# A change to a kernel

A Trainium2 kernel in Tile for eight cores. Each change is traced through the code before it is run; then its result is given, and at the end why.

## The inputs

From the reference program:

~~~python
kernel_name = 'mk_hybrid_d1_jaxref_r8_0e3858'
~~~

The reference program's inputs, by name, type and shape, before any split over the cores:

~~~text
L0_attn_a_hidden_states: bfloat16 [4, 1024, 128]
L0_attn_a_Wq: bfloat16 [128, 128]
L0_attn_a_bq: bfloat16 [128]
L0_attn_a_Wk: bfloat16 [128, 128]
L0_attn_a_bk: bfloat16 [128]
L0_attn_a_Wv: bfloat16 [128, 128]
L0_attn_a_bv: bfloat16 [128]
L0_attn_a_Wo: bfloat16 [128, 128]
L0_attn_a_bo: bfloat16 [128]
L0_attn_b_Wq: bfloat16 [128, 128]
L0_attn_b_bq: bfloat16 [128]
L0_attn_b_Wk: bfloat16 [128, 128]
L0_attn_b_bk: bfloat16 [128]
L0_attn_b_Wv: bfloat16 [128, 128]
L0_attn_b_bv: bfloat16 [128]
L0_attn_b_Wo: bfloat16 [128, 128]
L0_attn_b_bo: bfloat16 [128]
L0_ffn_gate_w: bfloat16 [32, 128]
L0_ffn_gate_bias: bfloat16 [32]
L0_ffn_expert_gate: bfloat16 [32, 64, 128]
L0_ffn_expert_up: bfloat16 [32, 64, 128]
L0_ffn_expert_down: bfloat16 [32, 128, 64]
L0_ffn_shared_gate: bfloat16 [128, 128]
L0_ffn_shared_up: bfloat16 [128, 128]
L0_ffn_shared_down: bfloat16 [128, 128]
~~~

## The kernel

This version passes the check below.

~~~python
from contextlib import ExitStack
import numpy as np
import ml_dtypes
import concourse.bass as bass
import concourse.tile as tile
from concourse import mybir
from concourse.libnrt import (
    PhysicalAddress,
    get_dma_mask_from_physical,
    logical_to_physical_core_id,
)
from concourse.kernels.custom_comms.operand import DstId, remote_transfer
F32 = mybir.dt.float32
F32R = mybir.dt.float32r
BF16 = mybir.dt.bfloat16
F16 = mybir.dt.float16
I32 = mybir.dt.int32
ACT = mybir.ActivationFunctionType
ALU = mybir.AluOpType
AX = mybir.AxisListType
NC = 8
S, E = 1024, 128
OWN = 512
LH, RH = 25, 9
NK = LH + OWN + RH
QB = 86
NB = 6
SCALE = 8.0 ** -0.5
NEG = -1e30
def input_shard_spec():
    return {"L0_attn_a_hidden_states": (("core_a", "core_b"), None, None)}
def _block(b):
    nq = min(QB, OWN - QB * b)
    return nq, nq + LH + RH
def _mask_table():
    m = np.zeros((2, QB, NB, 128), np.float32)
    for hf in range(2):
        for b in range(NB):
            nq, nk = _block(b)
            i = hf * OWN + QB * b + np.arange(nq)[:, None]
            j = hf * OWN + QB * b - LH + np.arange(nk)[None, :]
            cs = i // 10 * 10
            ce = np.minimum(cs + 10, S)
            ok = ((j >= cs) & (j < ce)) | ((j >= i - 25) & (j < cs))
            ok &= (j >= 0) & (j < S)
            m[hf, :nq, b, :nk] = np.where(ok, 0.0, NEG)
    return m.reshape(2, QB, NB * 128).astype(ml_dtypes.bfloat16)
def _const_f32():
    c = np.zeros((128, 132), np.float32)
    c[:, :128] = np.eye(128)
    for j in range(4):
        c[:, 128 + j] = (np.arange(128) // 8) % 4 == j
    return c
def _selector():
    m = np.zeros((32, 16, 128), np.float16)
    for pr in range(16):
        m[2 * pr, pr, 0:64] = 1
        m[2 * pr + 1, pr, 64:128] = 1
    return m.reshape(32, 16 * 128)
def kernel(tc, ins, outs):
    nc = tc.nc
    out = outs[0]
    g = lambda k: ins["L0_" + k]
    V, A, P, T = nc.vector, nc.scalar, nc.gpsimd, nc.tensor
    pid = nc.partition_id()
    hf = pid % 2
    x_in = g("attn_a_hidden_states")
    mask_d = nc.inline_tensor(_mask_table(), name="mask_tab")
    sel_d = nc.inline_tensor(_selector(), name="selector")
    cf_d = nc.inline_tensor(_const_f32(), name="const_f32")
    with (
        nc.allow_low_precision(reason="fp16/bf16 operands with fp32 accumulation"),
        nc.allow_non_contiguous_dma(reason="small bias loads"),
        tc.tile_pool(name="const", bufs=1) as cp,
        tc.tile_pool(name="work", bufs=2) as wp,
        tc.tile_pool(name="big", bufs=1) as bp,
        tc.tile_pool(name="rot3", bufs=3) as rp,
        tc.tile_pool(name="epool", bufs=5) as ep,
        tc.tile_pool(name="dram", bufs=2, space=bass.MemoryType.DRAM) as dp,
        tc.tile_pool(name="ps_s", bufs=3, space=bass.MemoryType.PSUM) as pss,
        tc.tile_pool(name="ps_m", bufs=1, space=bass.MemoryType.PSUM) as psm,
        tc.tile_pool(name="ps_a", bufs=1, space=bass.MemoryType.PSUM) as psa,
        ExitStack() as ctx,
    ):
        xs = bp.tile([128, OWN], F16, name="xs")
        xr = bp.tile([128, OWN], F16, name="xr")
        gas = [bp.tile([128, 8, 2, E], BF16, name=f"ga{hx}") for hx in range(2)]
        ctx.enter_context(tc.manual_schedule())
        xo = cp.tile([128, 4, E], BF16, name="xo")
        nc.sync.dma_start(
            out=xo[:].rearrange("p (h t) e -> p h (t e)", h=2),
            in_=x_in[0, bass.ds(hf * OWN, OWN), :].rearrange("(h p t) e -> p h (t e)", h=2, t=2))
        xh = cp.tile([LH + RH, E], BF16, name="xh")
        cf = cp.tile([128, 132], F32, name="cf")
        nc.scalar.dma_start(out=cf[:], in_=cf_d[:, :])
        nc.scalar.dma_start(out=xh[:], in_=x_in[0, OWN - LH:OWN + RH, :])
        ident = cf[:, 0:128]
        hms = cf[:, 128:132]
        nhalf = cp.tile([128, 8], F32, name="nhalf")
        V.memset(nhalf[:], -0.5)
        idb = cp.tile([128, 128], BF16, name="idb")
        wT, wn = {}, {}
        small = ("attn_a_Wk", "attn_a_Wv", "attn_a_Wq", "attn_a_Wo",
                 "ffn_gate_w", "ffn_shared_gate", "ffn_shared_up", "ffn_shared_down",
                 "attn_b_Wq", "attn_b_Wk", "attn_b_Wv", "attn_b_Wo")
        def load_w(eng, k):
            w = cp.tile([g(k).shape[0], 128], BF16, name=k + "_n")
            eng.dma_start(out=w[:], in_=g(k)[:, :])
            wn[k] = w
        load_w(nc.gpsimd, small[0])
        load_w(nc.scalar, small[1])
        load_w(nc.gpsimd, small[2])
        mk = cp.tile([QB, NB, 128], BF16, name="mk")
        nc.scalar.dma_start(
            out=mk[:],
            in_=mask_d[bass.ds(hf, 1), :, :].rearrange("o q (b k) -> (o q) b k", b=NB))
        bcol_b = cp.tile([128, 4], BF16, name="bcol_b")
        bcols = ("attn_a_bq", "attn_a_bv", "attn_b_bq", "attn_b_bk")
        nc.sync.dma_start(out=bcol_b[:, 0:1], in_=g(bcols[0])[:].unsqueeze(1))
        brow = cp.tile([128, 3, 128], BF16, name="brow")
        brows = ("attn_a_bo", "attn_b_bo", "attn_b_bv")
        dperm = dp.tile([16, 128, 2, 64], BF16, name="dperm")
        for s in range(2):
            nc.sync.dma_start(
                out=dperm[:, :, s], in_=g("ffn_expert_down").rearrange("(e s) h i -> s e h i", s=2)[s])
        egT = cp.tile([128, 16, 128], BF16, name="egT")
        nc.sync.dma_start_transpose(
            egT[:].rearrange("p e i -> p (e i)"), g("ffn_expert_gate").rearrange("e i h -> (e i) h"))
        euT = cp.tile([128, 16, 128], BF16, name="euT")
        nc.sync.dma_start_transpose(
            euT[:].rearrange("p e i -> p (e i)"), g("ffn_expert_up").rearrange("e i h -> (e i) h"))
        edT = cp.tile([128, 16, 128], BF16, name="edT")
        nc.sync.dma_start_transpose(
            edT[:].rearrange("p e h -> p (e h)"), dperm[:].rearrange("e h s i -> (e h) (s i)"))
        gb_b = cp.tile([128, 32], BF16, name="gb_b")
        sel = cp.tile([32, 16, 128], F16, name="sel_w")
        def late_loads():
            load_w(nc.gpsimd, small[3])
            nc.gpsimd.dma_start(out=bcol_b[:, 1:2], in_=g(bcols[1])[:].unsqueeze(1))
            nc.gpsimd.dma_start(out=brow[:, 0], in_=g(brows[0])[:].unsqueeze(0).to_broadcast([128, 128]))
            for k in small[4:]:
                load_w(nc.gpsimd, k)
            for i, k in list(enumerate(brows))[1:]:
                nc.gpsimd.dma_start(out=brow[:, i], in_=g(k)[:].unsqueeze(0).to_broadcast([128, 128]))
            nc.gpsimd.dma_start(out=gb_b[:], in_=g("ffn_gate_bias")[:].unsqueeze(0).to_broadcast([128, 32]))
            nc.gpsimd.dma_start(out=sel[:].rearrange("e p k -> e (p k)"), in_=sel_d[:, :])
            for i in range(2, 4):
                nc.gpsimd.dma_start(out=bcol_b[:, i:i + 1], in_=g(bcols[i])[:].unsqueeze(1))
        def transpose_w(keys, dts):
            ps = psm.tile([128, 512], F32, name="m")
            pb = ps[:].bitcast(BF16)
            for i, k in enumerate(keys):
                n = g(k).shape[0]
                T.transpose(pb[:, 128 * i:128 * i + n], wn[k][:], idb[:n, :n])
            for i, (k, dt) in enumerate(zip(keys, dts)):
                n = g(k).shape[0]
                w = cp.tile([128, n], dt, name=k)
                V.tensor_copy(w[:], pb[:, 128 * i:128 * i + n])
                wT[k] = w
        def ln_stats(src, n, t):
            st = wp.tile([128, 4, 6], F32, name="ln_st")
            mv = wp.tile([128, 4, 2], F32, name="ln_mv", bufs=4)
            for i in range(t):
                V.bn_stats(st[:n, i], src[:n, i])
            for i in range(t):
                V.bn_aggr(mv[:n, i], st[:n, i])
            rr = wp.tile([128, 4], F32, name="ln_rr", bufs=4)
            P.tensor_scalar(rr[:n, :t], mv[:n, :t, 1], 1e-5, 1.0, ALU.add, ALU.mult)
            P.tensor_tensor(rr[:n, :t], rr[:n, :t], nhalf[:n, :t], ALU.pow)
            return mv, rr
        def ln_apply(dst, src, n, t, mvrr):
            mv, rr = mvrr
            for i in range(t):
                V.tensor_scalar(dst[:n, i], src[:n, i], mv[:n, i, 0:1], rr[:n, i:i + 1],
                                ALU.subtract, ALU.mult)
        def small_ps():
            return psm.tile([128, 512], F32, name="m")
        def slot_ps():
            return pss.tile([128, 2, 512], F32, name="s")[:, 0]
        def moe_pre(xin, hx, bank=small_ps):
            src = xin[:, 2 * hx:2 * hx + 2]
            st = ln_stats(src, 128, 2)
            yield
            xl = wp.tile([128, 2, E], F32, name="xl_m")
            ln_apply(xl, src, 128, 2, st)
            ps = bank()
            for t in range(2):
                T.transpose(ps[:, 128 * t:128 * t + 128], xl[:, t], ident)
            xT32 = wp.tile([128, 256], F32, name="xT32")
            V.tensor_copy(xT32[:], ps[:, 0:256])
            xT16 = wp.tile([128, 256], F16, name="xT16")
            A.copy(xT16[:], ps[:, 0:256])
            yield xT16
            pl = bank()
            for t in range(2):
                T.matmul(pl[:, 32 * t:32 * t + 32], lhsT=xT32[:, 128 * t:128 * t + 128], rhs=gw[:],
                         start=True, stop=True, skip_group_check=True)
            th = wp.tile([128, 2, 32], F32, name="th")
            A.activation(th[:].rearrange("p t e -> p (t e)"), pl[:, 0:64], ACT.Tanh, scale=0.5)
            yield
            ch = wp.tile([128, 2, 32], F32, name="ch")
            V.scalar_tensor_tensor(out=ch[:], in0=th[:], scalar=0.5,
                                   in1=gbh[:].unsqueeze(1).to_broadcast([128, 2, 32]), op0=ALU.mult, op1=ALU.add)
            sco = wp.tile([128, 2, 32], F32, name="sco")
            P.tensor_scalar(sco[:], th[:], 0.5, 0.5, ALU.mult, ALU.add)
            mx = wp.tile([128, 2, 4, 8], F32, name="mx")
            for t in range(2):
                for gr in range(4):
                    V.max(mx[:, t, gr], ch[:, t, 8 * gr:8 * gr + 8])
            gs = wp.tile([128, 2, 8], F32, name="gs")
            V.memset(gs[:], -3e38)
            yield
            V.tensor_tensor(gs[:, :, 0:4].unsqueeze(3), mx[:, :, :, 0:1], mx[:, :, :, 1:2], ALU.add)
            gm = wp.tile([128, 2, 8], F32, name="gm")
            for t in range(2):
                V.max(gm[:, t], gs[:, t])
            gsel = wp.tile([128, 2, 4], F32, name="gsel")
            V.tensor_tensor(gsel[:], gs[:, :, 0:4], gm[:, :, 1:2].to_broadcast([128, 2, 4]), ALU.is_ge)
            mkd = wp.tile([128, 2, 32], F32, name="mkd")
            V.tensor_tensor(mkd[:].rearrange("p t (g e) -> p (t g) e", g=4),
                            ch[:].rearrange("p t (g e) -> p (t g) e", g=4),
                            gsel[:].rearrange("p t g -> p (t g)").unsqueeze(2).to_broadcast([128, 8, 8]),
                            ALU.mult)
            m8 = wp.tile([128, 2, 8], F32, name="m8")
            rep = wp.tile([128, 2, 32], F32, name="rep")
            for t in range(2):
                V.max(m8[:, t], mkd[:, t])
            for t in range(2):
                V.match_replace(rep[:, t], m8[:, t], mkd[:, t], -1e30)
            wk = wp.tile([128, 2, 32], F32, name="wk")
            sm = wp.tile([128, 2], F32, name="sm")
            for t in range(2):
                V.scalar_tensor_tensor(out=wk[:, t], in0=rep[:, t], scalar=-1e29, in1=sco[:, t],
                                       op0=ALU.is_lt, op1=ALU.mult, accum_out=sm[:, t:t + 1])
            V.tensor_scalar(sm[:], sm[:], 1e-20, 0.4, ALU.add, ALU.mult)
            V.reciprocal(sm[:], sm[:])
            for t in range(2):
                V.tensor_scalar(wk[:, t], wk[:, t], sm[:, t:t + 1], None, ALU.mult)
            yield
            pw = bank()
            for t in range(2):
                T.transpose(pw[0:32, 128 * t:128 * t + 128], wk[:, t], ident)
            wTs = wp.tile([32, 256], F16, name="wTs")
            V.tensor_copy(wTs[:], pw[0:32, 0:256])
            yield src, xT16, wTs
        def last(gen):
            for r in gen:
                pass
            return r
        def moe_hidden():
            return (wp.tile([128, 17, 256], F16, name="H"), wp.tile([128, 16, 256], F16, name="wB"))
        def w_dma(wTs, wB):
            wd = dp.tile([32, 256], F16, name="wd")
            nc.sync.dma_start(out=wd[:], in_=wTs[:])
            for s in range(2):
                nc.sync.dma_start(
                    out=wB[64 * s:64 * s + 64],
                    in_=wd[:].rearrange("(e s) t -> s e t", s=2)[s].unsqueeze(0).to_broadcast([64, 16, 256]))
        def w_pe(wTs, wB, k):
            sc = pss.tile([128, 2, 512], F32, name="s")
            for i in range(4):
                T.matmul(sc[:, i // 2, 256 * (i % 2):256 * (i % 2) + 256], lhsT=sel[:, 4 * k + i], rhs=wTs[:],
                         start=True, stop=True, skip_group_check=True)
            A.copy(wB[:, 4 * k:4 * k + 4].rearrange("p a b -> p (a b)"), sc[:].rearrange("p a b -> p (a b)"))
        def slot_mm(xT16, pp, evac):
            sc = pss.tile([128, 2, 512], F32, name="s")
            n = 2 if pp < 8 else 1
            for kk, (we, ws) in enumerate(((egT, sgT), (euT, suT))):
                for i in range(n):
                    lhsT = we[:, 2 * pp + i] if pp < 8 else ws[:]
                    T.matmul(sc[:, kk, 256 * i:256 * i + 256], lhsT=lhsT, rhs=xT16[:],
                             start=True, stop=True, skip_group_check=True)
            a = wp.tile([128, 512], F16, name="silu", bufs=6)
            A.activation(a[:, 0:256 * n], sc[:, 0, 0:256 * n], ACT.Silu)
            up = sc[:, 1, 0:256 * n]
            if evac:
                ub = wp.tile([128, 512], F16, name="up", bufs=6)
                A.copy(ub[:, 0:256 * n], up)
                up = ub[:, 0:256 * n]
            return a[:, 0:256 * n], up
        def slot_hu(H, pp, au):
            hp = H[:, 2 * pp:2 * pp + au[0].shape[1] // 256].rearrange("p a b -> p (a b)")
            V.tensor_tensor(hp, *au, ALU.mult)
        def moe_mul(eng, H, wB, pp):
            hp = H[:, 2 * pp:2 * pp + 2].rearrange("p a b -> p (a b)")
            eng.tensor_tensor(hp, hp, wB[:, 2 * pp:2 * pp + 2].rearrange("p a b -> p (a b)"), ALU.mult)
        def moe_down(H, acc, prs):
            for pr in prs:
                for t in range(2):
                    T.matmul(acc[:, 128 * t:128 * t + 128], lhsT=H[:, pr, 128 * t:128 * t + 128],
                             rhs=(edT[:, pr] if pr < 16 else sdT[:]),
                             start=(pr == 16 and t == 0), stop=(pr == 15), skip_group_check=True)
        def moe_out(dst, acc, src):
            V.tensor_tensor(dst[:].rearrange("p t e -> p (t e)"), acc[:, 0:256],
                            src.rearrange("p t e -> p (t e)"), ALU.add)
        def step(gen, n=1):
            for _ in range(n):
                r = next(gen, None)
            return r
        xlh = bp.tile([128, 1, E], F32, name="xl_h")
        xl = bp.tile([128, 4, E], F32, name="xl_a")
        st = ln_stats(xo, 128, 4)
        sth = ln_stats(xh[:].unsqueeze(1), LH + RH, 1)
        late_loads()
        V.tensor_copy(idb[:], ident)
        bcol = cp.tile([128, 4], F32, name="bcol")
        bqs = cp.tile([128, 1], F32, name="bqs")
        gbh = cp.tile([128, 32], F32, name="gbh")
        V.tensor_copy(bcol[:, 0:1], bcol_b[:, 0:1])
        transpose_w(small[0:3], [F32] * 3)
        ln_apply(xl, xo, 128, 4, st)
        ln_apply(xlh, xh[:].unsqueeze(1), LH + RH, 1, sth)
        xT = bp.tile([128, NK], F32, name="xT_a")
        pt = pss.tile([128, 2, 512], F32, name="s")
        for t in range(4):
            T.transpose(pt[:, 0, 128 * t:128 * t + 128], xl[:, t], ident)
        T.transpose(pt[:, 1, 0:LH + RH], xlh[:LH + RH, 0], ident[:LH + RH, :LH + RH])
        V.tensor_copy(xT[:, LH:LH + OWN].rearrange("f (h p t) -> f h t p", h=2, t=2),
                      pt[:, 0].rearrange("f (h t p) -> f h t p", h=2, t=2))
        A.copy(xT[:, 0:LH], pt[:, 1, 0:LH])
        A.copy(xT[:, LH + OWN:], pt[:, 1, LH:LH + RH])
        kT = bp.tile([128, NK], F32, name="kT_a")
        pk = pss.tile([128, 2, 512], F32, name="s")
        T.matmul(pk[:, 0], lhsT=wT["attn_a_Wk"][:], rhs=xT[:, 0:512], start=True, stop=True)
        T.matmul(pk[:, 1, 0:NK - 512], lhsT=wT["attn_a_Wk"][:], rhs=xT[:, 512:], start=True, stop=True)
        A.copy(kT[:, 0:512], pk[:, 0])
        A.copy(kT[:, 512:], pk[:, 1, 0:NK - 512])
        qm = bp.tile([128, 4, OWN], F32, name="qm_a")
        pq = pss.tile([128, 2, 512], F32, name="s")
        T.matmul(pq[:, 0], lhsT=wT["attn_a_Wq"][:], rhs=xT[:, LH:LH + OWN], start=True, stop=True)
        q32 = bp.tile([128, OWN], F32, name="q32_a")
        V.tensor_scalar(q32[:], pq[:, 0], bcol[:, 0:1], SCALE, ALU.add, ALU.mult)
        for j in range(4):
            V.tensor_scalar(qm[:, j], q32[:], hms[:, j:j + 1], None, ALU.mult)
        vb = bp.tile([128, NB, 16, 10], F32R, name="vb_a")
        on = cp.tile([128, NB, 16, 2], F32, name="ones_a")
        vp = bp.tile([128, 8, 4, 160], F16, name="vp")
        P.memset(vp[:].rearrange("p a b c -> p (a b c)"), 0.0)
        V.memset(on[:].rearrange("p b h d -> p (b h d)"), 1.0)
        V.tensor_copy(vb[:, :, :, 8:10], on[:])
        pv = pss.tile([128, 2, 512], F32, name="s")
        for b in range(NB):
            nq, nk = _block(b)
            T.matmul(pv[:nk, b // 4, 128 * (b % 4):128 * (b % 4) + 128], lhsT=xT[:, QB * b:QB * b + nk],
                     rhs=wT["attn_a_Wv"][:], start=True, stop=True, skip_group_check=True)
        for b0, b1, i in ((0, 4, 0), (4, 5, 1), (5, 6, 1)):
            nk = _block(b0)[1]
            c0 = 128 * (b0 % 4)
            V.tensor_copy(vb[:nk, b0:b1, :, 0:8].rearrange("p b h d -> p (b h) d"),
                          pv[:nk, i, c0:c0 + 128 * (b1 - b0)].rearrange("p (h d) -> p h d", d=8))
        oT = bp.tile([128, OWN], F32, name="oT_a")
        pes, os_ = {}, {}
        def a_qk(b):
            nq, nk = _block(b)
            q0 = QB * b
            pes[b] = wp.tile([128, 4, 4 * QB], F32R, name="pe")
            sc = [pss.tile([128, 2, 512], F32, name="s") for _ in range(2)]
            for j in range(4):
                for gg in range(4):
                    T.matmul(sc[gg // 2][:nk, gg % 2, j * nq:(j + 1) * nq],
                             lhsT=kT[32 * gg:32 * gg + 32, q0:q0 + nk],
                             rhs=qm[32 * gg:32 * gg + 32, j, q0:q0 + nq],
                             start=(j == 0), stop=False, skip_group_check=True)
            for gg in range(4):
                T.matmul(sc[gg // 2][:nk, gg % 2, 0:4 * nq], lhsT=mk[:nq, b, 0:nk],
                         rhs=idb[:nq, 0:nq].unsqueeze(1).to_broadcast([nq, 4, nq]),
                         start=False, stop=True, skip_group_check=True)
            for gp in range(2):
                A.activation(pes[b][:nk, 2 * gp:2 * gp + 2, 0:4 * nq], sc[gp][:nk, :, 0:4 * nq], ACT.Exp)
        def a_pv(b):
            nq, nk = _block(b)
            acc = psa.tile([128, 512], F32, name="a")
            for h in range(16):
                hw = min(16, h + 8)
                T.matmul(acc[:nq, h * 10:hw * 10],
                         lhsT=pes[b][:nk, h // 4, (h % 4) * nq:(h % 4 + 1) * nq],
                         rhs=vb[:nk, b, h:hw, :].rearrange("p h d -> p (h d)"),
                         start=True, stop=True, skip_group_check=True)
            av = acc[:nq, 0:160].rearrange("p (h d) -> p h d", d=10)
            rc = wp.tile([128, 16, 1], F32, name="rc")
            V.reciprocal(rc[:nq], av[:, :, 8:9])
            os_[b] = wp.tile([128, 16, 8], F32, name="o_a")
            V.tensor_tensor(os_[b][:nq], av[:, :, 0:8], rc[:nq].to_broadcast([nq, 16, 8]), ALU.mult)
        def a_tr(b):
            nq, nk = _block(b)
            pt = psm.tile([128, 512], F32, name="m")
            T.transpose(pt[:, 0:nq], os_[b][:nq].rearrange("p h d -> p (h d)"), ident[:nq, :nq])
            V.tensor_scalar(oT[:, QB * b:QB * b + nq], pt[:, 0:nq], bcol[:, 1:2], None, ALU.add)
        x1 = bp.tile([128, 4, E], F32, name="x1")
        def a_wo(hx):
            ps = psm.tile([128, 512], F32, name="m")
            for t in range(2):
                lhsT = oT[:].rearrange("f (h p t) -> f h t p", h=2, t=2)[:, hx, t]
                T.matmul(ps[:, 128 * t:128 * t + 128], lhsT=lhsT, rhs=wT["attn_a_Wo"][:],
                         start=True, stop=True, skip_group_check=True)
            V.tensor_tensor(x1[:, 2 * hx:2 * hx + 2].rearrange("p t e -> p (t e)"), ps[:, 0:256],
                            xb[:, 2 * hx:2 * hx + 2].rearrange("p t e -> p (t e)"), ALU.add)
        a_qk(0)
        transpose_w(small[3:4], [F32])
        a_qk(1)
        a_pv(0)
        xb = bp.tile([128, 4, E], F32, name="xb")
        P.tensor_tensor(xb[:], xo[:], brow[:, 0:1].to_broadcast([128, 4, 128]), ALU.add)
        for b in range(2, NB):
            a_qk(b)
            if b == 2:
                V.tensor_copy(bcol[:, 1:4], bcol_b[:, 1:4])
                V.tensor_scalar(bqs[:], bcol[:, 2:3], SCALE, None, ALU.mult)
                V.tensor_scalar(gbh[:], gb_b[:], 0.5, None, ALU.add)
            a_tr(b - 2)
            a_pv(b - 1)
            if b == 3:
                transpose_w(small[4:], [F32] + [BF16] * 6 + [F32])
                sgT, suT, sdT, gw = (wT["ffn_" + k] for k in ("shared_gate", "shared_up", "shared_down", "gate_w"))
            if b == 4:
                a_wo(0)
                p0 = moe_pre(x1, 0)
                step(p0)
        a_tr(NB - 2)
        xT0 = step(p0)
        a_pv(NB - 1)
        step(p0, 2)
        a_tr(NB - 1)
        a_wo(1)
        cc = ctx.enter_context(tc.collective(
            replica_groups=[list(range(NC))], sems=3, shared_outs=[xr[:], gas[0][:], gas[1][:]]))
        x2 = bp.tile([128, 4, E], F32, name="x2")
        x2b = bp.tile([128, 4, E], F32, name="x2b")
        qb = bp.tile([128, 4, OWN], F16, name="qm_b")
        kb = bp.tile([128, 2, OWN], F16, name="kT_b")
        def b_v(si, t0, n, ps):
            V.tensor_tensor(
                vp[:, 4 * si + t0:4 * si + t0 + n].rearrange("p t g (j c) -> p t (g j) c", c=40)[:, :, :, 0:8],
                ps.rearrange("p (t h d) -> p t h d", t=n, d=8),
                brow[:, 2].rearrange("p (h d) -> p h d", d=8).unsqueeze(1).to_broadcast([128, n, 16, 8]), ALU.add)
        def b_own(hx):
            c = slice(256 * hx, 256 * hx + 256)
            P.tensor_tensor(x2b[:, 2 * hx:2 * hx + 2], x2[:, 2 * hx:2 * hx + 2],
                            brow[:, 1:2].to_broadcast([128, 2, 128]), ALU.add)
            st = ln_stats(x2[:, 2 * hx:2 * hx + 2], 128, 2)
            yield
            xl = wp.tile([128, 2, E], F32, name="xl_m")
            ln_apply(xl, x2[:, 2 * hx:2 * hx + 2], 128, 2, st)
            ps = psm.tile([128, 512], F32, name="m")
            for t in range(2):
                T.transpose(ps[:, 128 * t:128 * t + 128], xl[:, t], ident)
            V.tensor_copy(xs[:, c], ps[:, 0:256])
            yield
            ps = pss.tile([128, 2, 512], F32, name="s")
            T.matmul(ps[:, 0, 0:256], lhsT=wT["attn_b_Wq"][:], rhs=xs[:, c], start=True, stop=True, skip_group_check=True)
            T.matmul(ps[:, 1, 0:256], lhsT=wT["attn_b_Wk"][:], rhs=xs[:, c], start=True, stop=True, skip_group_check=True)
            for t in range(2):
                T.matmul(ps[:, 0, 256 + 128 * t:384 + 128 * t], lhsT=xs[:, c][:, 128 * t:128 * t + 128],
                         rhs=wT["attn_b_Wv"][:], start=True, stop=True, skip_group_check=True)
            q16 = wp.tile([128, 256], F16, name="q16")
            A.activation(q16[:], ps[:, 0, 0:256], ACT.Identity, bias=bqs[:], scale=SCALE)
            A.activation(kb[:, 0, c], ps[:, 1, 0:256], ACT.Identity, bias=bcol[:, 3:4])
            for j in range(4):
                V.tensor_scalar(qb[:, j, c], q16[:], hms[:, j:j + 1], None, ALU.mult)
            b_v(0, 2 * hx, 2, ps[:, 0, 256:512])
            yield
        def moe_first(p0, p1, xT0):
            h0, h1 = moe_hidden(), moe_hidden()
            m0, m1 = {}, {}
            def a0(*pps):
                for pp in pps:
                    m0[pp] = slot_mm(xT0, pp, pp in (0, 1, 2, 3, 4, 5))
            def b0(*pps):
                for pp in pps:
                    slot_hu(h0[0], pp, m0[pp])
            step(p1)
            a0(8, 0)
            step(p0)
            a0(1)
            xT1 = step(p1)
            b0(8, 0)
            a0(2)
            step(p1)
            w_dma(step(p0)[2], h0[1])
            b0(1)
            a0(3, 4)
            step(p1)
            a0(5)
            step(p1)
            b0(2, 3)
            wTs1 = step(p1)[2]
            a0(6)
            b0(4, 5)
            a0(7)
            b0(6)
            m1[8] = slot_mm(xT1, 8, False)
            b0(7)
            for i in range(8):
                m1[i] = slot_mm(xT1, i, False)
                slot_hu(h1[0], (8, *range(8))[i], m1[(8, *range(8))[i]])
                moe_mul(P if i % 2 == 0 else V, *h0, i)
                if i in (1, 2, 3, 4):
                    w_pe(wTs1, h1[1], i - 1)
                if i >= 4:
                    moe_mul(P if i in (5, 6) else V, *h1, i - 4)
            slot_hu(h1[0], 7, m1[7])
            for i in range(4, 8):
                moe_mul(P if i == 4 else V, *h1, i)
            return h0, h1
        def moe_end(h, src, dst):
            acc = psa.tile([128, 512], F32, name="a")
            moe_down(h[0], acc, (16, *range(16)))
            moe_out(dst, acc, src)
        h0, h1 = moe_first(p0, moe_pre(x1, 1), xT0)
        moe_end(h0, x1[:, 0:2], x2[:, 0:2])
        o0, o1 = b_own(0), b_own(1)
        step(o0)
        moe_end(h1, x1[:, 2:4], x2[:, 2:4])
        step(o1)
        step(o0, 2)
        def send():
            for arm in tc.SwitchCoreId([mybir.EngineType.Pool], n=256):
                dst = logical_to_physical_core_id(arm.logical ^ 1, arm.node_id_4, trn_type="TRN2")
                pa = PhysicalAddress.from_phys(dst)
                mask = get_dma_mask_from_physical(arm.pa.phys, dst)
                cc.remote_dma_fused([remote_transfer(
                    dst_ids=[DstId(rid=pa.rid, pnc=pa.pnc)], dma_engine_mask=mask,
                    remote_sem=cc.sems[0].sem, src=xs[:], dst=xr[:])])
                cc.wait_inc(cc.sems[0], bin(mask).count("1"), acquire=[xr[:]])
        def kv_partner():
            ps = pss.tile([128, 2, 512], F32, name="s")
            T.matmul(ps[:, 0], lhsT=wT["attn_b_Wk"][:], rhs=xr[:], start=True, stop=True)
            for t in range(4):
                T.matmul(ps[:, 1, 128 * t:128 * t + 128], lhsT=xr[:, 128 * t:128 * t + 128],
                         rhs=wT["attn_b_Wv"][:], start=True, stop=True, skip_group_check=True)
            A.activation(kb[:, 1], ps[:, 0], ACT.Identity, bias=bcol[:, 3:4])
            b_v(1, 0, 4, ps[:, 1])
        units = [(qh, kt) for qh in range(2) for kt in range(8)]
        NU = len(units)
        es, ss, dns, pns, oaccs = {}, {}, {}, {}, {}
        x3 = bp.tile([128, 4, E], F32, name="x3")
        def qk(m):
            qh, kt = units[m // 2]
            p, si, t = m % 2, kt // 4, kt % 4
            if p == 0:
                es[m // 2] = ep.tile([128, 2, 2, 2, 2, 256], BF16, name="e")
            sc = [pss.tile([128, 2, 512], F32, name="s") for _ in range(2)]
            for jx in range(2):
                for gg in range(4):
                    T.matmul(sc[gg // 2][:, gg % 2, 256 * jx:256 * jx + 256],
                             lhsT=kb[32 * gg:32 * gg + 32, si, 128 * t:128 * t + 128],
                             rhs=qb[32 * gg:32 * gg + 32, 2 * p + jx, 256 * qh:256 * qh + 256],
                             start=True, stop=True, skip_group_check=True)
            for gp in range(2):
                A.activation(es[m // 2][:, p, gp].rearrange("p i j q -> p i (j q)"), sc[gp][:], ACT.Exp)
        def den(m):
            n, p = m // 2, m % 2
            if p == 0:
                dns[n] = psm.tile([128, 512], F32, name="m")
            for i in range(8):
                gp, gi, jx = i // 4, i // 2 % 2, i % 2
                T.matmul(dns[n][:, 0:256], lhsT=idb[:], rhs=es[n][:, p, gp, gi, jx],
                         start=(p == 0 and i == 0), stop=(p == 1 and i == 7))
            if p == 1:
                rcp = rp.tile([128, 256], BF16, name="rcp")
                dsb = rp.tile([128, 256], F32, name="dsb")
                V.tensor_copy(dsb[:], dns[n][:, 0:256])
                V.reciprocal(rcp[:], dsb[:])
                pns[n] = es[n][:].bitcast(F16)
                for u in range(4):
                    dst = pns[n][:, u // 2, u % 2].rearrange("p i j q -> p (i j) q")
                    src = es[n][:, u // 2, u % 2].rearrange("p i j q -> p (i j) q")
                    for eng, lo, hi in {2: ((V, 0, 2), (P, 2, 4)), 3: ((P, 0, 4),)}.get(u, ((V, 0, 4),)):
                        eng.tensor_tensor(dst[:, lo:hi], src[:, lo:hi],
                                          rcp[:].unsqueeze(1).to_broadcast([128, hi - lo, 256]), ALU.mult)
        def pv(n):
            qh, kt = units[n]
            if kt == 0:
                oaccs[qh] = psa.tile([128, 512], F32, name="a")
            for j in range(4):
                for gg in range(4):
                    T.matmul(oaccs[qh][32 * gg:32 * gg + 32, 0:256],
                             lhsT=vp[:, kt, gg, 32 * j:32 * j + 32], rhs=pns[n][:, j // 2, gg // 2, gg % 2, j % 2],
                             start=(kt == 0 and j == 0), stop=(kt == 7 and j == 3), skip_group_check=True)
            if kt == 7:
                obs[qh] = wp.tile([128, 256], F32, name="ob")
                V.tensor_copy(obs[qh][:], oaccs[qh][:, 0:256])
        obs = {}
        def wo(qh):
            ps = slot_ps()
            for t in range(2):
                T.matmul(ps[:, 128 * t:128 * t + 128], lhsT=obs[qh][:, 128 * t:128 * t + 128],
                         rhs=wT["attn_b_Wo"][:], start=True, stop=True, skip_group_check=True)
            V.tensor_tensor(x3[:, 2 * qh:2 * qh + 2].rearrange("p t e -> p (t e)"), ps[:, 0:256],
                            x2b[:, 2 * qh:2 * qh + 2].rearrange("p t e -> p (t e)"), ALU.add)
        qk(0)
        step(o1)
        for m in range(2 * NU):
            if m == 0:
                step(o1)
                send()
            if m == 7:
                kv_partner()
            if m + 1 < 2 * NU:
                qk(m + 1)
            if m % 2 == 0 and m >= 6:
                pv(m // 2 - 3)
            den(m)
            if m == 21:
                wo(0)
                p0 = moe_pre(x3, 0, slot_ps)
            if m == 25:
                step(p0)
        xT0 = step(p0)
        pv(NU - 3)
        pv(NU - 2)
        step(p0)
        pv(NU - 1)
        step(p0)
        wo(1)
        ov = out.rearrange("b (c h p t) e -> p (b c) h (t e)", c=2, h=2, t=2)
        ys = [bp.tile([128, 2, E], BF16, name=f"y{hx}") for hx in range(2)]
        def gather(hx):
            return cc.remote_dma_broadcast_einops(gas[hx][:], ys[hx][:], remote_sem=cc.sems[1 + hx],
                                                  repeat="R p t e -> S p R t e")
        def store(hx, inc):
            cc.wait_inc(cc.sems[1 + hx], inc, acquire=[gas[hx][:]])
            nc.sync.dma_start(out=ov[:, :, hx], in_=gas[hx][:].rearrange("p r t e -> p r (t e)"))
        h0, h1 = moe_first(p0, moe_pre(x3, 1, slot_ps), xT0)
        moe_end(h0, x3[:, 0:2], ys[0])
        i0 = gather(0)
        moe_end(h1, x3[:, 2:4], ys[1])
        i1 = gather(1)
        store(0, i0)
        store(1, i1)
~~~

## The check

Each version is built for the chip and then run in the instruction-level simulator with its race detector on. The run must end, and the outputs must be finite and agree with the reference within bounds. A version can fail by a data race, a semaphore race, a deadlock, NaN or inf, wrong values, a read of memory that it has not written, or a refusal by the build. The simulator fills memory that was never written with NaN and refuses most reads of bytes that still belong to an earlier tile. Tile gives a tile its slot at its first write; tiles of one tag take their slots in the order in which the code first writes them, while other ready work may be reordered; a deadlock over slots is found when the kernel is built.

## Change 1, to the kernel above

~~~diff
--- before.py
+++ after.py
@@ -27,6 +27,7 @@
 NB = 6
 SCALE = 8.0 ** -0.5
 NEG = -1e30
+SAFE = 60.0
 def input_shard_spec():
     return {"L0_attn_a_hidden_states": (("core_a", "core_b"), None, None)}
 def _block(b):
@@ -46,10 +47,11 @@
             m[hf, :nq, b, :nk] = np.where(ok, 0.0, NEG)
     return m.reshape(2, QB, NB * 128).astype(ml_dtypes.bfloat16)
 def _const_f32():
-    c = np.zeros((128, 132), np.float32)
+    c = np.zeros((128, 148), np.float32)
     c[:, :128] = np.eye(128)
     for j in range(4):
         c[:, 128 + j] = (np.arange(128) // 8) % 4 == j
+    c[:, 132:] = np.arange(128)[:, None] // 8 == np.arange(16)
     return c
 def _selector():
     m = np.zeros((32, 16, 128), np.float16)
@@ -91,7 +93,7 @@
             out=xo[:].rearrange("p (h t) e -> p h (t e)", h=2),
             in_=x_in[0, bass.ds(hf * OWN, OWN), :].rearrange("(h p t) e -> p h (t e)", h=2, t=2))
         xh = cp.tile([LH + RH, E], BF16, name="xh")
-        cf = cp.tile([128, 132], F32, name="cf")
+        cf = cp.tile([128, 148], F32, name="cf")
         nc.scalar.dma_start(out=cf[:], in_=cf_d[:, :])
         nc.scalar.dma_start(out=xh[:], in_=x_in[0, OWN - LH:OWN + RH, :])
         ident = cf[:, 0:128]
@@ -99,6 +101,9 @@
         nhalf = cp.tile([128, 8], F32, name="nhalf")
         V.memset(nhalf[:], -0.5)
         idb = cp.tile([128, 128], BF16, name="idb")
+        hblk = cp.tile([128, 16], BF16, name="hblk")
+        ones = cp.tile([128, 1], F32, name="ones")
+        V.memset(ones[:], 1.0)
         wT, wn = {}, {}
         small = ("attn_a_Wk", "attn_a_Wv", "attn_a_Wq", "attn_a_Wo",
                  "ffn_gate_w", "ffn_shared_gate", "ffn_shared_up", "ffn_shared_down",
@@ -173,6 +178,31 @@
             for i in range(t):
                 V.tensor_scalar(dst[:n, i], src[:n, i], mv[:n, i, 0:1], rr[:n, i:i + 1],
                                 ALU.subtract, ALU.mult)
+        def safe_heads(sq_q, sq_k, bank):
+            nq, n = len(sq_q), len(sq_q) + len(sq_k)
+            ps = bank()
+            for i, sq in enumerate((*sq_q, *sq_k)):
+                T.matmul(ps[:, 16 * i:16 * i + 16], lhsT=sq, rhs=hblk[:], start=True, stop=True, skip_group_check=True)
+            mx = wp.tile([128, 2, 16], F32, name="sh_mx")
+            for i, (lo, hi) in enumerate(((0, nq), (nq, n))):
+                V.tensor_reduce(mx[:, i], ps[:, 16 * lo:16 * hi].rearrange("p (t h) -> p h t", h=16),
+                                axis=AX.X, op=ALU.max)
+            yield
+            ps = bank()
+            for i in range(2):
+                T.transpose(ps[0:16, 128 * i:128 * i + 128], mx[:, i], ident)
+            m2 = wp.tile([16, 2], F32, name="sh_m2")
+            V.tensor_reduce(m2[:], ps[0:16, 0:256].rearrange("h (a t) -> h a t", a=2), axis=AX.X, op=ALU.max)
+            ok = wp.tile([16, 1], F32, name="sh_ok")
+            V.tensor_scalar(ok[:], m2[:, 0:1], m2[:, 1:2], SAFE * SAFE, ALU.mult, ALU.is_le)
+            yield
+            ps = bank()
+            T.matmul(ps[0:1, 0:1], lhsT=ok[:], rhs=ones[0:16], start=True, stop=True)
+            cnt = wp.tile([1, 1], I32, name="sh_cnt")
+            V.tensor_copy(cnt[:], ps[0:1, 0:1])
+            yield cnt
+        def unsafe(cnt):
+            return nc.values_load(cnt[0:1, 0:1], min_val=0, max_val=16) < 16
         def small_ps():
             return psm.tile([128, 512], F32, name="m")
         def slot_ps():
@@ -186,8 +216,8 @@
             ps = bank()
             for t in range(2):
                 T.transpose(ps[:, 128 * t:128 * t + 128], xl[:, t], ident)
-            xT32 = wp.tile([128, 256], F32, name="xT32")
-            V.tensor_copy(xT32[:], ps[:, 0:256])
+            xT32 = wp.tile([128, 2, 256], F32, name="xT32")[:, 0]
+            V.tensor_copy(xT32, ps[:, 0:256])
             xT16 = wp.tile([128, 256], F16, name="xT16")
             A.copy(xT16[:], ps[:, 0:256])
             yield xT16
@@ -303,6 +333,7 @@
         sth = ln_stats(xh[:].unsqueeze(1), LH + RH, 1)
         late_loads()
         V.tensor_copy(idb[:], ident)
+        V.tensor_copy(hblk[:], cf[:, 132:148])
         bcol = cp.tile([128, 4], F32, name="bcol")
         bqs = cp.tile([128, 1], F32, name="bqs")
         gbh = cp.tile([128, 32], F32, name="gbh")
@@ -325,13 +356,17 @@
         T.matmul(pk[:, 1, 0:NK - 512], lhsT=wT["attn_a_Wk"][:], rhs=xT[:, 512:], start=True, stop=True)
         A.copy(kT[:, 0:512], pk[:, 0])
         A.copy(kT[:, 512:], pk[:, 1, 0:NK - 512])
+        sqk = wp.tile([128, NK], BF16, name="sq_b", bufs=3)
+        A.activation(sqk[:], kT[:], ACT.Square)
         qm = bp.tile([128, 4, OWN], F32, name="qm_a")
         pq = pss.tile([128, 2, 512], F32, name="s")
         T.matmul(pq[:, 0], lhsT=wT["attn_a_Wq"][:], rhs=xT[:, LH:LH + OWN], start=True, stop=True)
-        q32 = bp.tile([128, OWN], F32, name="q32_a")
-        V.tensor_scalar(q32[:], pq[:, 0], bcol[:, 0:1], SCALE, ALU.add, ALU.mult)
+        q32 = bp.tile([128, 4, E], F32, name="x3")[:].rearrange("p t e -> p (t e)")
+        V.tensor_scalar(q32, pq[:, 0], bcol[:, 0:1], SCALE, ALU.add, ALU.mult)
         for j in range(4):
-            V.tensor_scalar(qm[:, j], q32[:], hms[:, j:j + 1], None, ALU.mult)
+            V.tensor_scalar(qm[:, j], q32, hms[:, j:j + 1], None, ALU.mult)
+        sqq = wp.tile([128, NK], BF16, name="sq_b", bufs=3)
+        A.activation(sqq[:, 0:OWN], q32, ACT.Square)
         vb = bp.tile([128, NB, 16, 10], F32R, name="vb_a")
         on = cp.tile([128, NB, 16, 2], F32, name="ones_a")
         vp = bp.tile([128, 8, 4, 160], F16, name="vp")
@@ -386,6 +421,35 @@
             pt = psm.tile([128, 512], F32, name="m")
             T.transpose(pt[:, 0:nq], os_[b][:nq].rearrange("p h d -> p (h d)"), ident[:nq, :nq])
             V.tensor_scalar(oT[:, QB * b:QB * b + nq], pt[:, 0:nq], bcol[:, 1:2], None, ALU.add)
+        def a_exact(blocks):
+            for b in blocks:
+                nq, nk = _block(b)
+                q0 = QB * b
+                pes[b] = wp.tile([128, 4, 4 * QB], F32R, name="pe")
+                for gp in range(2):
+                    sc = pss.tile([128, 2, 512], F32, name="s")
+                    for i in range(2):
+                        r = 32 * (2 * gp + i)
+                        for j in range(4):
+                            T.matmul(sc[:nq, i, 128 * j:128 * j + nk], lhsT=qm[r:r + 32, j, q0:q0 + nq],
+                                     rhs=kT[r:r + 32, q0:q0 + nk], start=(j == 0), stop=False, skip_group_check=True)
+                    for i in range(2):
+                        T.matmul(sc[:nq, i].rearrange("q (j k) -> q j k", j=4)[:, :, 0:nk], lhsT=idb[:nq, 0:nq],
+                                 rhs=mk[:nq, b, 0:nk].unsqueeze(1).to_broadcast([nq, 4, nk]),
+                                 start=False, stop=True, skip_group_check=True)
+                    sv = sc[:nq].rearrange("q i (j k) -> q (i j) k", j=4)[:, :, 0:nk]
+                    mx = wp.tile([128, 8], F32, name="ax_mx")
+                    V.tensor_reduce(mx[:nq], sv, axis=AX.X, op=ALU.max)
+                    pq = wp.tile([128, 16, 256], F16, name="wB")[:, 0:8].bitcast(F32)
+                    V.tensor_tensor(pq[:nq, :, 0:nk], sv, mx[:nq].unsqueeze(2).to_broadcast([nq, 8, nk]), ALU.subtract)
+                    A.activation(pq[:nq, :, 0:nk], pq[:nq, :, 0:nk], ACT.Exp)
+                    for i in range(2):
+                        pt = psm.tile([128, 512], F32, name="m")
+                        for j in range(4):
+                            T.transpose(pt[:nk, j * nq:(j + 1) * nq], pq[:nq, 4 * i + j, 0:nk], ident[:nq, :nq])
+                        V.tensor_copy(pes[b][:nk, 2 * gp + i, 0:4 * nq], pt[:nk, 0:4 * nq])
+                a_pv(b)
+                a_tr(b)
         x1 = bp.tile([128, 4, E], F32, name="x1")
         def a_wo(hx):
             ps = psm.tile([128, 512], F32, name="m")
@@ -398,6 +462,9 @@
         a_qk(0)
         transpose_w(small[3:4], [F32])
         a_qk(1)
+        sh = safe_heads([sqq[:, 128 * i:128 * i + 128] for i in range(4)],
+                        [sqk[:, c:c + 128] for c in (0, 128, 256, 384, NK - 128)], small_ps)
+        step(sh)
         a_pv(0)
         xb = bp.tile([128, 4, E], F32, name="xb")
         P.tensor_tensor(xb[:], xo[:], brow[:, 0:1].to_broadcast([128, 4, 128]), ALU.add)
@@ -412,7 +479,11 @@
             if b == 3:
                 transpose_w(small[4:], [F32] + [BF16] * 6 + [F32])
                 sgT, suT, sdT, gw = (wT["ffn_" + k] for k in ("shared_gate", "shared_up", "shared_down", "gate_w"))
+            if b in (2, 3):
+                cnt = step(sh)
             if b == 4:
+                with tc.If(unsafe(cnt)):
+                    a_exact((0, 1, 2))
                 a_wo(0)
                 p0 = moe_pre(x1, 0)
                 step(p0)
@@ -421,6 +492,8 @@
         a_pv(NB - 1)
         step(p0, 2)
         a_tr(NB - 1)
+        with tc.If(unsafe(cnt)):
+            a_exact((3, 4, 5))
         a_wo(1)
         cc = ctx.enter_context(tc.collective(
             replica_groups=[list(range(NC))], sems=3, shared_outs=[xr[:], gas[0][:], gas[1][:]]))
@@ -428,6 +501,7 @@
         x2b = bp.tile([128, 4, E], F32, name="x2b")
         qb = bp.tile([128, 4, OWN], F16, name="qm_b")
         kb = bp.tile([128, 2, OWN], F16, name="kT_b")
+        qs16 = bp.tile([128, OWN], F16, name="qs_b")
         def b_v(si, t0, n, ps):
             V.tensor_tensor(
                 vp[:, 4 * si + t0:4 * si + t0 + n].rearrange("p t g (j c) -> p t (g j) c", c=40)[:, :, :, 0:8],
@@ -452,11 +526,11 @@
             for t in range(2):
                 T.matmul(ps[:, 0, 256 + 128 * t:384 + 128 * t], lhsT=xs[:, c][:, 128 * t:128 * t + 128],
                          rhs=wT["attn_b_Wv"][:], start=True, stop=True, skip_group_check=True)
-            q16 = wp.tile([128, 256], F16, name="q16")
-            A.activation(q16[:], ps[:, 0, 0:256], ACT.Identity, bias=bqs[:], scale=SCALE)
+            q16 = qs16[:, c]
+            A.activation(q16, ps[:, 0, 0:256], ACT.Identity, bias=bqs[:], scale=SCALE)
             A.activation(kb[:, 0, c], ps[:, 1, 0:256], ACT.Identity, bias=bcol[:, 3:4])
             for j in range(4):
-                V.tensor_scalar(qb[:, j, c], q16[:], hms[:, j:j + 1], None, ALU.mult)
+                V.tensor_scalar(qb[:, j, c], q16, hms[:, j:j + 1], None, ALU.mult)
             b_v(0, 2 * hx, 2, ps[:, 0, 256:512])
             yield
         def moe_first(p0, p1, xT0):
@@ -534,11 +608,8 @@
         NU = len(units)
         es, ss, dns, pns, oaccs = {}, {}, {}, {}, {}
         x3 = bp.tile([128, 4, E], F32, name="x3")
-        def qk(m):
-            qh, kt = units[m // 2]
-            p, si, t = m % 2, kt // 4, kt % 4
-            if p == 0:
-                es[m // 2] = ep.tile([128, 2, 2, 2, 2, 256], BF16, name="e")
+        def b_scores(qh, kt, p):
+            si, t = kt // 4, kt % 4
             sc = [pss.tile([128, 2, 512], F32, name="s") for _ in range(2)]
             for jx in range(2):
                 for gg in range(4):
@@ -546,6 +617,46 @@
                              lhsT=kb[32 * gg:32 * gg + 32, si, 128 * t:128 * t + 128],
                              rhs=qb[32 * gg:32 * gg + 32, 2 * p + jx, 256 * qh:256 * qh + 256],
                              start=True, stop=True, skip_group_check=True)
+            return sc
+        def b_pv(acc, pn, kt):
+            for j in range(4):
+                for gg in range(4):
+                    T.matmul(acc[32 * gg:32 * gg + 32, 0:256],
+                             lhsT=vp[:, kt, gg, 32 * j:32 * j + 32], rhs=pn[:, j // 2, gg // 2, gg % 2, j % 2],
+                             start=(kt == 0 and j == 0), stop=(kt == 7 and j == 3), skip_group_check=True)
+        def b_exact(qh):
+            acc = psa.tile([128, 512], F32, name="a")
+            for kt in range(8):
+                mx = wp.tile([128, 2, 256], F32, name="xT32")
+                sa = []
+                for p in range(2):
+                    sc = b_scores(qh, kt, p)
+                    sv = wp.tile([128, 17, 256], F16, name="H")[:, 0:16].bitcast(F32)
+                    sv = sv.rearrange("k a b -> k (a b)").rearrange("k (h q) -> k h q", q=256)
+                    for gp in range(2):
+                        A.copy(sv[:, 4 * gp:4 * gp + 4], sc[gp][:].rearrange("k i (j q) -> k (i j) q", j=2))
+                    V.tensor_reduce(mx[:, p], sv.rearrange("k h q -> k q h"), axis=AX.X, op=ALU.max)
+                    sa.append(sv)
+                V.tensor_tensor(mx[:, 0], mx[:, 0], mx[:, 1], ALU.max)
+                e = ep.tile([128, 2, 2, 2, 2, 256], BF16, name="e")
+                for p in range(2):
+                    V.tensor_tensor(sa[p], sa[p], mx[:, 0:1].to_broadcast([128, 8, 256]), ALU.subtract)
+                    A.activation(e[:, p].rearrange("k b c d q -> k (b c d) q"), sa[p], ACT.Exp)
+                ev = e[:].rearrange("k a b c d q -> k (a b c d) q")
+                V.tensor_reduce(mx[:, 0], ev.rearrange("k h q -> k q h"), axis=AX.X, op=ALU.add)
+                rcp = rp.tile([128, 256], BF16, name="rcp")
+                V.reciprocal(rcp[:], mx[:, 0])
+                pn = e[:].bitcast(F16)
+                V.tensor_tensor(pn.rearrange("k a b c d q -> k (a b c d) q"), ev,
+                                rcp[:].unsqueeze(1).to_broadcast([128, 16, 256]), ALU.mult)
+                b_pv(acc, pn, kt)
+            V.tensor_copy(obs[qh][:], acc[:, 0:256])
+        def qk(m):
+            qh, kt = units[m // 2]
+            p = m % 2
+            if p == 0:
+                es[m // 2] = ep.tile([128, 2, 2, 2, 2, 256], BF16, name="e")
+            sc = b_scores(qh, kt, p)
             for gp in range(2):
                 A.activation(es[m // 2][:, p, gp].rearrange("p i j q -> p i (j q)"), sc[gp][:], ACT.Exp)
         def den(m):
@@ -572,11 +683,7 @@
             qh, kt = units[n]
             if kt == 0:
                 oaccs[qh] = psa.tile([128, 512], F32, name="a")
-            for j in range(4):
-                for gg in range(4):
-                    T.matmul(oaccs[qh][32 * gg:32 * gg + 32, 0:256],
-                             lhsT=vp[:, kt, gg, 32 * j:32 * j + 32], rhs=pns[n][:, j // 2, gg // 2, gg % 2, j % 2],
-                             start=(kt == 0 and j == 0), stop=(kt == 7 and j == 3), skip_group_check=True)
+            b_pv(oaccs[qh], pns[n], kt)
             if kt == 7:
                 obs[qh] = wp.tile([128, 256], F32, name="ob")
                 V.tensor_copy(obs[qh][:], oaccs[qh][:, 0:256])
@@ -601,7 +708,19 @@
             if m % 2 == 0 and m >= 6:
                 pv(m // 2 - 3)
             den(m)
+            if m == 9:
+                sqs = []
+                for src in (kb[:, 0], kb[:, 1], qs16[:]):
+                    sq = wp.tile([128, NK], BF16, name="sq_b", bufs=3)
+                    P.tensor_tensor(sq[:, 0:OWN], src, src, ALU.mult)
+                    sqs.append([sq[:, 128 * i:128 * i + 128] for i in range(4)])
+            if m == 13:
+                sh = safe_heads(sqs[2], sqs[0] + sqs[1], slot_ps)
+            if m in (13, 15, 17):
+                cnt = step(sh)
             if m == 21:
+                with tc.If(unsafe(cnt)):
+                    b_exact(0)
                 wo(0)
                 p0 = moe_pre(x3, 0, slot_ps)
             if m == 25:
@@ -612,6 +731,8 @@
         step(p0)
         pv(NU - 1)
         step(p0)
+        with tc.If(unsafe(cnt)):
+            b_exact(1)
         wo(1)
         ov = out.rearrange("b (c h p t) e -> p (b c) h (t e)", c=2, h=2, t=2)
         ys = [bp.tile([128, 2, E], BF16, name=f"y{hx}") for hx in range(2)]
~~~

### Trace

1. The diff, in its order.
- `SAFE`; `_const_f32` and `cf` widen from 132 to 148 columns, 16 of them a head-block indicator.
- New const tiles `hblk` [128,16] BF16 and `ones` [128,1] F32.
- New `safe_heads` and `unsafe`: work tags `sh_mx`, `sh_m2`, `sh_ok`, `sh_cnt`, and PSUM through `bank`.
- `xT32` becomes [128,2,256], with plane 0 used by `moe_pre`.
- `sqk` and `sqq` under tag `sq_b` (3 slots); `q32` moves to tag `x3`.
- New `a_exact`: tags `pe`, `wB`, `ax_mx` and, through `a_pv`, `rc` and `o_a`; PSUM `s`, `m`, `a`.
- Two `tc.If` blocks in attention a, and three `step(sh)` calls.
- `q16` becomes a slice of the persistent `qs16`.
- `qk` and `pv` are split into `b_scores` and `b_pv`; new `b_exact` on tags `e`, `H`, `xT32`, `rcp`, `a`, `s`.
- Squares at m=9, `safe_heads` at m=13, 15, 17, and Ifs at m=21 and before `wo(1)`.

2. Constants. `c[:, 132:]` is 148-132 = 16 wide, and `np.arange(128)[:, None] // 8 == np.arange(16)` is [128,16]. `hms = cf[:, 128:132]` is unchanged. `V.tensor_copy(hblk[:], cf[:, 132:148])` stands next to the `idb` copy, after the `cf` load, before the first `safe_heads` step. `ones` is memset at the top. All have writers.

3. `safe_heads` for attention a. `kT` is written at 0:512 and 512:546, so `sqk` reads 546 written columns. `sqq[:, 0:OWN]` is written and only 4 slices of 128 are read. Key slices start at 0, 128, 256, 384 and 418; the last ends at 546. Nine products of 16 columns give 144 columns, under 512. The reduce views are (t h) with t=4 and t=5. The `mx[:, i]` transposes give [16,128] each in 256 columns; `m2` is [16,2]. `ok` is q²·k² <= 3600, with one pointer scalar and one immediate. The last matmul has K=16, M=1, N=1 and gives a count, copied to I32. Each operand sits in SBUF, each product in PSUM, and only V reads it. Legal.

4. Are unwritten halo values squared? `xh` holds rows 487 to 520 on every core, 34 rows, and `ln_apply` and the two `A.copy` lines fill both ends of `xT`. Finite, so no NaN enters the count.

5. Is `cnt` available before its use? Step one precedes `a_pv(0)`; b=2 gives the second yield, b=3 the third, which is `cnt`. The If at b=4 reads it. For attention b, m=13, 15 and 17 give the three yields, and m=21 reads. `sh_cnt` has two slots and only two tiles are ever made. Closed.

6. Tag `x3`, one slot, now holds `q32` first. Its readers are the four `qm` scalings and the `sqq` Square, all before attention b. The later `x3` tile is first written in `wo(0)`, by which time those reads are behind it and Tile tracks the release. `a_exact` reads `qm`, not `q32`. Closed.

7. Slots for `a_exact((0, 1, 2))` at b=4. `pe` has two slots: `pes[3]` was read by `a_pv(3)`, and `pes[4]` is live until b=5. One slot is free and each exact block frees it in its own `a_pv`. `o_a`: `os_[3]` waits for `a_tr(3)`; the other slot cycles through blocks 0, 1, 2. `m` and `a` have one slot and no open user: `a_pv(3)` has drained through `os_[3]`. `s` needs one of three. `wB` is not yet held by any MoE. If slots come from a free pool no cycle exists. At the second If `pes[5]` and `os_[5]` are spent, so blocks 3, 4, 5 run with both slots free. The `p0` generator has four of its yields done and holds no PSUM.

8. Content of `a_exact`. `wB[:, 0:8].bitcast(F32)` is [128,8,128]; nk is at most 86+34 = 120. Scores lie at 128·j in a bank, 4·128 = 512. The j=0 matmul has `start=True`; the Trainium skill's PSUM page says that this clears the bank's bits over the written quadrants, so j=1 to 3 overwrite and the mask matmul adds. Each bank takes one row group before the full-height mask matmul. `"q i (j k) -> q (i j) k"` merges, since 512 = 4·128. Transposes fill 4·86 = 344 columns. `a_wo(0)` needs queries 0 to 255; blocks 0 to 2 cover 0 to 257. Good.

9. Slots for `b_exact(0)` at m=21. `qk(22)` has opened `es[11]`; `pv(7)` ran at m=20, so `es[8]` to `es[11]` are live: four of five. The fifth serves each kt, freed by its `b_pv`. `a`: `oaccs[0]` was copied into `obs[0]` at `pv(7)`, and `oaccs[1]` starts with `pv(8)` at m=22. Free. `H` takes two per kt out of two; no MoE holds `H` then. `s` takes two per p, drained by `A.copy`. `xT32`: `p0` for x3 is created after the If. Would a strict rotation of `e` block? Kt=1 would then want `es[8]`, but slots come from a free pool, so no.

10. `b_exact(1)`: `pv(15)` has run, and `p0` has passed its gate matmul, so `xT32` has no reader left. `obs[1]` exists and is rewritten in place, before `wo(1)`.

11. Content of `b_exact`. `H[:, 0:16].bitcast(F32)` is 2048 elements, 8 by 256. Index h = 4·gp+2·i+j agrees with `e[:, p]` over (gp, gi, jx). The maximum is over all 16 heads, as `den` sums all 16. The max is consumed by both subtractions before `mx[:, 0]` is reused for the sum. `b_pv` indexes `pn` as before. `kb[:, 1]` is written at m=7.

12. Squares at m=9: `sq_b` has three slots, the earlier two spent, three taken. `qs16` halves come from `step(o0, 2)` and `step(o1)` at m=0, and `kb[:, 1]` from m=7. GpSimd touches only SBUF. `qs16` never gets overwritten. Closed.

13. Space. Estimated old total per partition: big 60,944; const about 29,070; work about 72,020; rot3 4,608; epool 40,960; sum about 207,600. Added: `cf` 64, `hblk` 32, `ones` 32, `sq_b` about 3,360, `sh_*` about 450, `ax_mx` 64, `qs16` 1,024, `xT32` 2,048. Removed: `q32_a` 2,048 and `q16` 1,024. Net about 4,000, so near 211,600, plus a little padding, against about 208 KiB. It fits by about 1 KB; the margin is thin. PSUM stays 6+1+1 = 8 banks.

14. Ordering around the Ifs. The bodies contain no remote transfer, so cores may branch differently without an unmatched wait. Tile emits the semaphores and treats an If as one unit. How it joins the two paths is not printed. The values rest on the same formulas either way, and the untaken path leaves `oT` and `obs` as before.

15. Weighing. No step yields a fault. The riskiest new access is the `e` tile in `b_exact(0)` with four of five slots live; `pv(m // 2 - 3)` at m=20 releases the fifth. The remaining doubts are the thin SBUF margin and conditional blocks under manual scheduling. The forecast is a pass.

Verdict before the run: it passes the check (chance of passing: 77 in 100).

### Result

The version deadlocked.

~~~text
concourse.bass_interp.DeadlockException: Deadlock detected!
Tile pe_574 (needed by I-573, BassTileConditionalBlock from kernel.py::485) is waiting for a slot of tag 'pe' (without tag= or offset=, a tile's tag is its name) of pool 'work' (bufs=2); only 1 of that tag's slots is held (by pe_510), but this control-flow block can't start until as many are free as its body uses.
If the tiles on a line above must be live at the same time, raise bufs= for their tag or give some of them another tag.
Core 0, ins I-818, InstMatmult from kernel.py::458 deadlocked waiting for instruction I-735, InstTensorScalarPtr from kernel.py::423 to complete in instruction I-818
Core 0, ins I-818, InstMatmult from kernel.py::458 deadlocked waiting for instruction I-654, InstTensorScalarPtr from kernel.py::423 to complete in instruction I-818
Core 0, ins I-818, InstMatmult from kernel.py::458 deadlocked waiting for instruction I-815, InstMatmult from kernel.py::422 to start in instruction I-818
Core 0, ins I-818, InstMatmult from kernel.py::458 deadlocked waiting for instruction I-573, BassTileConditionalBlock from kernel.py::485 to start in instruction I-818
Core 0, ins I-819, InstMatmult from kernel.py::458 deadlocked waiting for instruction I-815, InstMatmult from kernel.py::422 to start in instruction I-819
Core 0, ins I-819, InstMatmult from kernel.py::458 deadlocked waiting for in
~~~

## Trying a fix

The message says that block I-573, the first `tc.If`, cannot start until as many `pe` slots are free as its body uses, while `pe_510` holds one of two. `a_qk(4)` opened `pes[4]` before the block and `a_pv(4)` reads it after, so the new `a_exact((0, 1, 2))`, which writes three `pe` tiles, waits for a slot released only behind it. Steps 7 and 9 counted one rotating slot as enough. The same slip stands twice more: `os_[3]` holds `o_a` until `a_tr(3)`, and `es[8]` to `es[11]` hold four of five `e` slots at `b_exact(0)`. The message is cut; its further waits are likely consequences. The bodies need tags with no live tile outside: `H` and `ob` are idle at the two `a_exact` blocks, `wB` at the two `b_exact` blocks, and they are large enough. More slots would strain SBUF.

~~~diff
--- before.py
+++ after.py
@@ -403,5 +403,5 @@
             for gp in range(2):
                 A.activation(pes[b][:nk, 2 * gp:2 * gp + 2, 0:4 * nq], sc[gp][:nk, :, 0:4 * nq], ACT.Exp)
-        def a_pv(b):
+        def a_pv(b, tag="o_a"):
             nq, nk = _block(b)
             acc = psa.tile([128, 512], F32, name="a")
@@ -415,5 +415,5 @@
             rc = wp.tile([128, 16, 1], F32, name="rc")
             V.reciprocal(rc[:nq], av[:, :, 8:9])
-            os_[b] = wp.tile([128, 16, 8], F32, name="o_a")
+            os_[b] = wp.tile([128, 16, 8], F32, name=tag)
             V.tensor_tensor(os_[b][:nq], av[:, :, 0:8], rc[:nq].to_broadcast([nq, 16, 8]), ALU.mult)
         def a_tr(b):
@@ -426,5 +426,5 @@
                 nq, nk = _block(b)
                 q0 = QB * b
-                pes[b] = wp.tile([128, 4, 4 * QB], F32R, name="pe")
+                pes[b] = wp.tile([128, 4, 4 * QB], F32R, name="H")
                 for gp in range(2):
                     sc = pss.tile([128, 2, 512], F32, name="s")
@@ -449,5 +449,5 @@
                             T.transpose(pt[:nk, j * nq:(j + 1) * nq], pq[:nq, 4 * i + j, 0:nk], ident[:nq, :nq])
                         V.tensor_copy(pes[b][:nk, 2 * gp + i, 0:4 * nq], pt[:nk, 0:4 * nq])
-                a_pv(b)
+                a_pv(b, "ob")
                 a_tr(b)
         x1 = bp.tile([128, 4, E], F32, name="x1")
@@ -639,5 +639,5 @@
                     sa.append(sv)
                 V.tensor_tensor(mx[:, 0], mx[:, 0], mx[:, 1], ALU.max)
-                e = ep.tile([128, 2, 2, 2, 2, 256], BF16, name="e")
+                e = wp.tile([128, 2, 2, 2, 2, 256], BF16, name="wB")
                 for p in range(2):
                     V.tensor_tensor(sa[p], sa[p], mx[:, 0:1].to_broadcast([128, 8, 256]), ALU.subtract)
~~~

Before each block all slots of the tags from which its body takes new tiles are free: `pes` needs 5,504 of the 8,704 bytes of `H`, `os_` 512 of 1,024 in `ob`, and `e` exactly the 8,192 of `wB`. No tag grows, so SBUF use is unchanged. PSUM tags `s`, `m` and `a` are drained at every block. The remaining risk is a fault hidden behind this one, in conditional bodies, views or the count load. A pass is likelier than not. Chance of passing: 77 in 100.

The patched version passed the check.

The run confirms that the three tag changes together let every block start and that outputs stay within bounds; the patched version was not run on a chip. No run tried the `o_a` or `e` hunk without the others, so neither is proven to be needed. The printed result does not say whether any core entered a body, so it shows that the blocks can be ordered, not that the exact paths compute the right values. The patch cures the fault: no block's body now takes tiles of a tag that has a tile live across that block. It keeps both exact paths and adds no slot.

## Why change 1 failed

The message gives the rule: a conditional block starts only when, for each tag from which its body takes new tiles, as many slots are free as those tiles use. Reuse inside the body did not lower the need for `pe` to the one slot that was free. Before the change the kernel had no `tc.If`: `a_qk(b)` could open one `pe` tile while the previous one waited for `a_pv(b - 1)`, since each tile waited only for its own slot.

On a chip. The build stops while the instructions are being ordered, so no program exists and nothing reaches a chip.

The trace in hindsight. Step 7 found the right numbers and closed wrongly: "One slot is free and each exact block frees it in its own `a_pv`." Its line "If slots come from a free pool no cycle exists" is false for the same reason. Step 7 made the same error for `o_a`, of which `os_[3]` held one slot, and again in saying that `s` needs one of three; the latter did no harm, since all three were free. Step 14 stated that Tile treats an If as one unit, but the trace never drew the consequence for slots.

For each tag from which the body takes new tiles, the free slots at the If had to be compared with the slots those tiles use, which cannot exceed the tag's `bufs`. Reuse inside a body is allowed once it has started: the patched version makes three `H` tiles in two slots. Then the last reader of each held tile had to be placed before or after the block.

Step 9 made the same error for `e`, and step 15 named that access as the riskiest but was content with the fifth slot, which the `pv` at m=20 does free; the four live tiles were released only after the If. Its "No step yields a fault" is therefore false.

To carry over. When a `tc.If` body takes tiles of a tag also used outside it, count the slots free at the block's start against the slots the body uses (at most the tag's `bufs`); that its tiles could take turns in fewer slots does not let the block start. Then check whether any held tile's last reader comes after the block.
